# A change to a kernel

A Trainium2 kernel in raw Bass. Each change is traced through the code before it is run; then its result is given, and at the end why.

## The inputs

From the reference program:

~~~python
kernel_name = 'mk_vit_tower_d1_tok_img1024_r4_37e685'
~~~

The reference program's inputs, by name, type and shape:

~~~text
x: float32 [64, 3, 96, 96]
L0_tok_W: float32 [256, 768]
L0_tok_b: float32 [256]
L0_tok_cls_token: float32 [1, 1, 256]
L0_tok_pos_enc: float32 [1, 37, 256]
L0_attn_time_mix_k: float32 [256]
L0_attn_time_mix_v: float32 [256]
L0_attn_time_mix_r: float32 [256]
L0_attn_time_decay: float32 [256]
L0_attn_time_first: float32 [256]
L0_attn_Wk: float32 [256, 256]
L0_attn_Wv: float32 [256, 256]
L0_attn_Wr: float32 [256, 256]
L0_attn_Wo: float32 [256, 256]
L0_attn_ln_w: float32 [256]
L0_attn_ln_b: float32 [256]
L0_ffn_w_gate: float32 [704, 256]
L0_ffn_w_up: float32 [704, 256]
L0_ffn_w_down: float32 [256, 704]
~~~

## The kernel

This version passes the check below.

~~~python
from contextlib import ExitStack
import concourse.bass as bass
from concourse import mybir
F32 = mybir.dt.float32
I32 = mybir.dt.int32
BF16 = mybir.dt.bfloat16
ALU = mybir.AluOpType
ACT = mybir.ActivationFunctionType
AX = mybir.AxisListType
P = 128
IMAGES, CH, SIDE, PATCH = 64, 3, 96, 16
NP = SIDE // PATCH
T = NP * NP + 1
C = 256
KC = C // P
FEAT = CH * PATCH * PATCH
FC = FEAT // P
INNER = 704
IC = -(-INNER // P)
IL = INNER - (IC - 1) * P
BLK = 16
XB, HB = C // BLK, INNER // BLK
GI = 17
GROUPS = -(-IMAGES // GI)
LAST = GROUPS - 1
GI_LAST = IMAGES - LAST * GI
GT = GI * T
GT_LAST = GI_LAST * T
HALF = -(-GI // 2) * T
TILES = -(-GT // P)
PIECES = [(0, 256), (256, 256), (512, 192)]
NPC = len(PIECES)
EPS = 1e-5
BELOW_ONE = 1.0 - 2.0 ** -22
MAGIC = float(2 ** 22)
B_BANKS, A_BANKS = 5, 3
GU_JOBS = 2 * KC * 2
DN_JOBS = 4
B_PRE = GU_JOBS + DN_JOBS
QUADS = [(0, 0), (1, 0), (0, 1), (1, 1)]
def is_first(grp):
    return isinstance(grp, int) and grp == 0
def is_last(grp):
    return isinstance(grp, int) and grp == LAST
def tokens(grp):
    return GT_LAST if is_last(grp) else GT
def tiles(grp):
    return -(-tokens(grp) // P)
def tile(grp, j):
    return min(P, tokens(grp) - P * j)
def halves(grp):
    images = tokens(grp) // T
    cut = -(-images // 2) * T
    return (0, cut), (cut, tokens(grp))
def a_order(last=False):
    order = [("em", 2), ("em", 3), ("zt", 0), ("zt", 1)] + ([] if last else [("em", 4)])
    order += [("zt", 2), ("zt", 3)] + ([] if last else [("zt", 4)])
    order += [(kind, q) for q in range(3) for kind in "rkv"] + [("wo", 0), ("wo", 1)]
    order += [(kind, 3) for kind in "rkv"] + ([] if last else [("em", 0)]) + [("wo", 2), ("wo", 3)]
    return order + ([] if last else [("wo", 4), ("em", 1)])
def b_order(n):
    order = [("xt", 0)]
    for j in range(n + 1):
        order += [("gu", j, p) for p in range(NPC)] if j < n else []
        order += [("ht", j - 1, 0), ("ht", j - 1, 1)] if j >= 1 else []
        order += [("xt", j + 1)] if j + 1 < n else []
        order += [("dn", j - 1)] if j >= 1 else []
    return order
A_JOBS, B_JOBS = len(a_order()), len(b_order(TILES))
assert A_JOBS % A_BANKS == 0 and B_JOBS % B_BANKS == 0
def build(nc, patches, patches_last, w_embed, vectors, w_mix, b, cls_token, pos_enc, w_gate, w_up, w_down, out):
    out_v = out.rearrange("i t c -> (i t) c")
    ctx = ExitStack()
    with ctx:
        def sb(name, shape, dt=F32):
            return ctx.enter_context(nc.sbuf_tensor(name, shape, dt))
        def sem(name):
            return ctx.enter_context(nc.semaphore(name))
        ident = sb("ident", [P, P])
        onehot = sb("onehot", [3 * T, GT], BF16)
        pos_part = sb("pos_part", [T, 3, C], BF16)
        pos_rest = sb("pos_rest", [T, 2, C])
        pos_rows = sb("pos_rows", [3 * T, C], BF16)
        pos = sb("pos", [T, C])
        pos_add = sb("pos_add", [T, C])
        vec = sb("vec", [P, 7, KC])
        one_minus = sb("one_minus", [P, 3, KC])
        decay_sg = sb("decay_sg", [P, KC])
        first_e = sb("first_e", [P, KC])
        decay_t = sb("decay_t", [P, KC, HALF])
        cst = sb("cst", [P, 8])
        mark = sb("mark", [P, 1])
        gu_nat = sb("gu_nat", [P, 2, IC, C])
        dn_nat = sb("dn_nat", [P, KC, INNER])
        w_t = sb("w_t", [P, FC, C])
        att_t = sb("att_t", [P, 4, KC, C])
        gu_t = sb("gu_t", [P, KC, 2 * INNER])
        dn_t = sb("dn_t", [P, IC, C])
        patch_t = sb("patch_t", [P, FC, GT])
        stats1 = sb("stats1", [P, TILES, 6])
        mv1 = sb("mv1", [P, TILES, 2])
        var1 = sb("var1", [P, TILES, 2])
        ln1 = sb("ln1", [P, TILES, 6])
        z = sb("z", [P, TILES, C])
        hu = sb("hu", [P, TILES, C])
        xt = sb("xt", [P, KC, GT])
        mixed = sb("mixed", [P, 3, KC, GT])
        r_sb = sb("r_sb", [P, KC, GT])
        s_sb = sb("s_sb", [P, HALF])
        sk_sb = sb("sk_sb", [P, HALF])
        skv_sb = sb("skv_sb", [P, HALF])
        rkv = sb("rkv", [P, KC, GT])
        h2 = sb("h2", [P, TILES, C])
        stats3 = sb("stats3", [P, TILES, 6])
        mv3 = sb("mv3", [P, TILES, 2])
        ln3 = sb("ln3", [P, TILES, 4])
        u2 = sb("u2", [P, TILES, C])
        q_v = sb("q_v", [P, INNER])
        q_m = sb("q_m", [P, INNER])
        q_max = sb("q_max", [P, HB])
        q_inv = sb("q_inv", [P, HB])
        w_sc = sb("w_sc", [P, HB])
        w_q = sb("w_q", [P, INNER], BF16)
        x_sc = sb("x_sc", [P, TILES, XB])
        x_q = sb("x_q", [P, TILES, C], BF16)
        x_dq = sb("x_dq", [P, TILES, C])
        x_dqt = sb("x_dqt", [P, TILES, KC, P])
        silu = sb("silu", [P, INNER])
        hid = sb("hid", [P, INNER])
        h_sc = sb("h_sc", [P, TILES, HB])
        h_q = sb("h_q", [P, 2, INNER], BF16)
        h_dq = sb("h_dq", [P, 2, INNER])
        h_dqt = sb("h_dqt", [P, 2, IC, P])
        res = sb("res", [P, TILES, C])
        banks = [ctx.enter_context(nc.psum_tensor(f"bank{i}", [P, 512], F32)) for i in range(8)]
        full = [sem(f"bank_full{i}") for i in range(8)]
        free = [sem(f"bank_free{i}") for i in range(8)]
        s_const = sem("constants_made")
        s_par = sem("small_parameters_loaded")
        s_w = sem("embed_weight_loaded")
        s_att = sem("mixing_weights_loaded")
        s_gu = [sem("gate_loaded"), sem("up_loaded")]
        s_dn = sem("down_loaded")
        s_x = sem("images_loaded")
        s_pos3 = sem("position_rows_ready")
        s_x0 = [sem(f"first_patches_loaded{j}") for j in range(TILES)]
        s_u2 = sem("x_normed")
        s_pos = sem("position_table_ready")
        s_vec = sem("vectors_on_channels")
        s_act = sem("decay_and_first_ready")
        s_prep = sem("small_vectors_ready")
        s_wq = sem("weight_quant_step")
        s_wt = sem("weights_transposed")
        s_bn1 = sem("ln1_stats_ready")
        s_ln1 = sem("ln1_step")
        s_z = sem("normed_ready")
        s_hu = sem("residual_ready")
        s_xt = sem("xt_ready")
        s_mix = sem("mix_own_part_ready")
        s_mixed = sem("mixed_ready")
        s_r = sem("receptance_ready")
        s_kv = sem("kv_step")
        s_bn3 = sem("ln3_step_vector")
        s_ln3 = sem("ln3_step_pool")
        s_xq = sem("x_quant_step")
        s_xdq = sem("x_dequantised")
        s_xdqt = sem("x_on_channels")
        s_silu = sem("silu_ready")
        s_hq = sem("h_quant_step")
        s_hdq = sem("h_dequantised")
        s_hdqt = sem("h_on_channels")
        s_out = sem("result_stored")
        def a_bank(grp, kind, i):
            if kind == "em" and i < 2:
                if is_first(grp):
                    return B_BANKS + i, 0
                grp, n = grp - 1, a_order().index((kind, i)) + 2
            else:
                n = a_order(is_last(grp)).index((kind, i)) + 2
            return B_BANKS + n % A_BANKS, grp * (A_JOBS // A_BANKS) + n // A_BANKS
        def b_bank(grp, *job):
            n = B_PRE + b_order(tiles(grp)).index(job)
            return n % B_BANKS, grp * (B_JOBS // B_BANKS) + n // B_BANKS
        def b_pre(n):
            return n % B_BANKS, n // B_BANKS
        CREDIT = TILES
        WQ_STEPS = 9
        XQ_STEPS = 8
        PAIRS = -(-TILES // 2)
        HQ_STEPS = 8
        KV_STEPS = 2
        LN1_STEPS = 4
        LN3_STEPS = 3
        block = ctx.enter_context(nc.Block())
        @block.sync
        def _(sp):
            def load_patches(grp):
                src = patches_last if is_last(grp) else patches[bass.ds(grp, 1), :, :, :].rearrange("o p c n -> p (o c) n")
                sp.dma_start(patch_t[:, :, 0:tokens(grp)], src).then_inc(s_x, 16)
            def store(grp, *js):
                for j in js:
                    bank, used = b_bank(grp, "dn", j)
                    sp.wait_ge(free[bank], used + 1)
                    sp.dma_start(out_v[bass.ds(grp * GT + j * P, tile(grp, j)), :],
                                 res[0:tile(grp, j), j, :]).then_inc(s_out, 16)
            sp.sem_inc(s_out, 16 * CREDIT)
            def load_ffn(m, w):
                sp.dma_start(gu_nat[:, m, 0:IC - 1, :],
                             w[0:(IC - 1) * P, :].rearrange("(i p) c -> p i c", p=P)).then_inc(s_gu[m], 16)
                sp.dma_start(gu_nat[0:IL, m, IC - 1, :], w[(IC - 1) * P:INNER, :]).then_inc(s_gu[m], 16)
            load_ffn(0, w_gate)
            sp.dma_start(w_t[:, :, :], w_embed).then_inc(s_w, 16)
            for j in range(TILES):
                cols = slice(j * P, j * P + tile(0, j))
                sp.dma_start(patch_t[:, :, cols], patches[0, :, :, cols]).then_inc(s_x0[j], 16)
            load_ffn(1, w_up)
            sp.dma_start(att_t[:, :, :, :], w_mix).then_inc(s_att, 16)
            sp.dma_start(dn_nat[:, :, :], w_down.rearrange("(d p) n -> p d n", p=P)).then_inc(s_dn, 16)
            def next_patches(grp, done):
                bank, used = a_bank(done, "em", tiles(done) - 1)
                sp.wait_ge(full[bank], used + 1)
                load_patches(grp)
            next_patches(1, 0)
            with sp.Fori(0, LAST - 2) as g:
                store(g, 0)
                next_patches(g + 2, g + 1)
                store(g, *range(1, TILES))
            store(LAST - 2, 0)
            next_patches(LAST, LAST - 1)
            store(LAST - 2, *range(1, TILES))
            store(LAST - 1, *range(TILES))
            store(LAST, *range(tiles(LAST)))
            sp.wait_ge(s_out, 16 * (CREDIT + TILES * LAST + tiles(LAST)))
        @block.gpsimd
        def _(pool):
            nc.gpsimd.memset(ident[:, :], 0.0).then_inc(s_const, 1)
            nc.gpsimd.memset(onehot[:, :], 0.0).then_inc(s_const, 1)
            pool.wait_ge(s_const, 2)
            nc.gpsimd.affine_select(out=ident[:, :], in_=ident[:, :], compare_op=ALU.not_equal, fill=1.0,
                                    base=0, pattern=[[-1, P]], channel_multiplier=1).then_inc(s_const, 1)
            oh = onehot[:, :].rearrange("p (i t) -> p i t", t=T)
            for part in range(3):
                nc.gpsimd.affine_select(out=oh, in_=oh, compare_op=ALU.not_equal, fill=1.0, base=-part * T,
                                        pattern=[[0, GI], [-1, T]], channel_multiplier=1).then_inc(s_const, 1)
                pool.wait_ge(s_const, 4 + part)
            for i, value in enumerate((-0.5, -0.5, -1.0, 1.0, 1.0, 1.0 + EPS, EPS, EPS * EPS)):
                nc.gpsimd.memset(cst[:, i:i + 1], value).then_inc(s_const, 1)
            pool.wait_ge(s_const, 14)
            def small(out, in0, in1, op, step):
                nc.gpsimd.tensor_tensor(out, in0, in1, op).then_inc(step, 1)
            def ln1_small(grp, j):
                n = tile(grp, j)
                base = (grp * TILES + j) * LN1_STEPS
                neg, one = cst[0:n, 2:3], cst[0:n, 3:4]
                pool.wait_ge(s_bn1, 3 * (grp * TILES + j) + 3)
                small(ln1[0:n, j, 0:2], var1[0:n, j, :], cst[0:n, 0:2], ALU.pow, s_ln1)
                small(ln1[0:n, j, 2:3], mv1[0:n, j, 0:1], neg, ALU.mult, s_ln1)
                pool.wait_ge(s_ln1, base + 2)
                small(ln1[0:n, j, 3:5], ln1[0:n, j, 0:2], ln1[0:n, j, 2:3].broadcast_to([n, 2]), ALU.mult, s_ln1)
                small(ln1[0:n, j, 5:6], ln1[0:n, j, 0:1], one, ALU.add, s_ln1)
            def ln3_small(grp, j):
                n = tile(grp, j)
                pool.wait_ge(s_bn3, 3 * (grp * TILES + j) + 3)
                base = (grp * TILES + j) * LN3_STEPS
                small(ln3[0:n, j, 1:2], ln3[0:n, j, 0:1], cst[0:n, 0:1], ALU.pow, s_ln3)
                small(ln3[0:n, j, 2:3], mv3[0:n, j, 0:1], cst[0:n, 2:3], ALU.mult, s_ln3)
                pool.wait_ge(s_ln3, base + 2)
                small(ln3[0:n, j, 3:4], ln3[0:n, j, 1:2], ln3[0:n, j, 2:3], ALU.mult, s_ln3)
            def blocks(ap):
                return ap.rearrange("p (k e) -> p k e", e=BLK)
            def x_dequant(grp, j):
                n = tile(grp, j)
                pool.wait_ge(s_xq, (grp * PAIRS + j // 2 + 1) * XQ_STEPS)
                nc.gpsimd.tensor_tensor(blocks(x_dq[0:n, j, :]), blocks(x_q[0:n, j, :]),
                                        x_sc[0:n, j, :].unsqueeze(2).broadcast_to([n, XB, BLK]),
                                        ALU.mult).then_inc(s_xdq, 1)
            def h_dequant(grp, j):
                n = tile(grp, j)
                pool.wait_ge(s_hq, (grp * TILES + j + 1) * HQ_STEPS)
                nc.gpsimd.tensor_tensor(blocks(h_dq[0:n, j % 2, :]), blocks(h_q[0:n, j % 2, :]),
                                        h_sc[0:n, j, :].unsqueeze(2).broadcast_to([n, HB, BLK]),
                                        ALU.mult).then_inc(s_hdq, 1)
            def phase(a, b):
                after = None if a is None or is_last(a) else a + 1
                for j in range(TILES + 1):
                    if a is not None and j == 4:
                        ln3_small(a, 0)
                        ln3_small(a, 1)
                    if b is not None and j < tiles(b):
                        h_dequant(b, j)
                    if a is not None:
                        for i in {0: (2, 3), 1: (4,)}.get(j, ()):
                            if i < tiles(a):
                                ln1_small(a, i)
                        if j == 4:
                            if after is not None:
                                ln1_small(after, 0)
                            x_dequant(a, 0)
                            x_dequant(a, 1)
                        if j == 5:
                            for i in range(2, tiles(a)):
                                ln3_small(a, i)
                            if after is not None:
                                ln1_small(after, 1)
                    if b is not None and j < 2:
                        for i in range(2 * j + 2, min(2 * j + 4, tiles(b))):
                            x_dequant(b, i)
            ln1_small(0, 0)
            ln1_small(0, 1)
            phase(0, None)
            with pool.Fori(0, LAST - 1) as g:
                phase(g + 1, g)
            phase(LAST, LAST - 1)
            phase(None, LAST)
        @block.scalar
        def _(act):
            act.dma_start(vec[:, :, :], vectors).then_inc(s_vec, 16)
            act.dma_start(pos[:, :], pos_enc[0, :, :]).then_inc(s_par, 16)
            act.dma_start(pos_add[0:1, :], cls_token[0, :, :]).then_inc(s_par, 16)
            act.dma_start(pos_add[1:T, :], b.rearrange("(a n) -> a n", a=1).broadcast_to([T - 1, C])).then_inc(s_par, 16)
            act.wait_ge(s_pos, 6)
            for part in range(3):
                act.dma_start(pos_rows[part * T:(part + 1) * T, :], pos_part[:, part, :]).then_inc(s_pos3, 16)
            def norm(grp, j):
                n = tile(grp, j)
                bank, used = a_bank(grp, "em", j)
                act.wait_ge(s_ln1, (grp * TILES + j + 1) * LN1_STEPS)
                nc.scalar.activation(z[0:n, j, :], banks[bank][0:n, 0:C], ACT.Identity,
                                     scale=ln1[0:n, j, 1:2], bias=ln1[0:n, j, 4:5]).then_inc(s_z, 1)
                nc.scalar.activation(hu[0:n, j, :], banks[bank][0:n, 0:C], ACT.Identity,
                                     scale=ln1[0:n, j, 5:6], bias=ln1[0:n, j, 3:4]).then_inc(free[bank], 1)
            def affine(grp, j):
                n = tile(grp, j)
                bank, used = a_bank(grp, "zt", j)
                act.wait_ge(full[bank], used + 1)
                nc.scalar.activation(xt[:, 0, j * P:j * P + n], banks[bank][:, 0:n], ACT.Identity,
                                     scale=vec[:, 3, 0:1], bias=vec[:, 4, 0:1]).then_inc(s_xt, 1)
                nc.scalar.activation(xt[:, 1, j * P:j * P + n], banks[bank][:, P:P + n], ACT.Identity,
                                     scale=vec[:, 3, 1:2], bias=vec[:, 4, 1:2]).then_inc(free[bank], 1)
            def own_parts(grp, hf):
                lo, hi = halves(grp)[hf]
                bank, used = a_bank(grp, "zt", min(-(-hi // P), tiles(grp)) - 1)
                act.wait_ge(free[bank], used + 1)
                for m in (2, 0, 1):
                    for k in range(KC):
                        nc.scalar.activation(mixed[:, m, k, lo:hi], xt[:, k, lo:hi], ACT.Copy,
                                             scale=vec[:, m, k:k + 1]).then_inc(s_mix, 1)
            def receptance(grp, i):
                d, hf = QUADS[i]
                lo, hi = halves(grp)[hf]
                bank, used = a_bank(grp, "r", i)
                act.wait_ge(full[bank], used + 1)
                nc.scalar.activation(r_sb[:, d, lo:hi], banks[bank][:, 0:hi - lo], ACT.Tanh,
                                     scale=0.5).then_inc(free[bank], 1)
            def x_norm(grp, j):
                n = tile(grp, j)
                act.wait_ge(s_ln3, (grp * TILES + j + 1) * LN3_STEPS)
                nc.scalar.activation(u2[0:n, j, :], h2[0:n, j, :], ACT.Identity,
                                     scale=ln3[0:n, j, 1:2], bias=ln3[0:n, j, 3:4]).then_inc(s_u2, 1)
            def x_out(grp, j):
                n = tile(grp, j)
                bank, used = b_bank(grp, "xt", j)
                act.wait_ge(full[bank], used + 1)
                nc.scalar.activation(x_dqt[:, j, :, 0:n],
                                     banks[bank][:, 0:KC * P].rearrange("p (k n) -> p k n", k=KC)[:, :, 0:n],
                                     ACT.Copy).then_inc(free[bank], 1)
            def silus(grp, j):
                n = tile(grp, j)
                if not (isinstance(grp, int) and grp == 0 and j == 0):
                    before = (grp, j - 1) if j else (grp - 1, tiles(grp - 1) - 1)
                    bank, used = b_bank(before[0], "gu", before[1], NPC - 1)
                    act.wait_ge(free[bank], used + 1)
                for p, (c0, cn) in enumerate(PIECES):
                    bank, used = b_bank(grp, "gu", j, p)
                    act.wait_ge(full[bank], used + 1)
                    nc.scalar.activation(silu[0:n, c0:c0 + cn], banks[bank][0:n, 0:cn], ACT.Silu).then_inc(s_silu, 1)
            def h_out(grp, j):
                n = tile(grp, j)
                for half in range(2):
                    bank, used = b_bank(grp, "ht", j, half)
                    act.wait_ge(full[bank], used + 1)
                    src = banks[bank][:, 0:3 * P].rearrange("p (k n) -> p k n", k=3)
                    if half == 0:
                        nc.scalar.activation(h_dqt[:, j % 2, 0:3, 0:n], src[:, :, 0:n], ACT.Copy).then_inc(free[bank], 1)
                    else:
                        nc.scalar.activation(h_dqt[:, j % 2, 3:5, 0:n], src[:, 0:2, 0:n], ACT.Copy).then_inc(s_hdqt, 1)
                        nc.scalar.activation(h_dqt[0:IL, j % 2, 5, 0:n], src[0:IL, 2, 0:n], ACT.Copy).then_inc(free[bank], 1)
            def ffn_weights():
                n = 0
                for m in range(2):
                    for k in range(KC):
                        for lo, hi in ((0, 384), (384, INNER)):
                            bank, used = b_pre(n)
                            act.wait_ge(full[bank], used + 1)
                            parts = []
                            for c0, cn in PIECES:
                                s, e = max(lo, c0), min(hi, c0 + cn)
                                if s < e:
                                    parts.append((2 * c0 + m * cn + s - c0, s - lo, e - s))
                            for i, (d0, s0, w) in enumerate(parts):
                                ins = nc.scalar.activation(gu_t[:, k, d0:d0 + w], banks[bank][:, s0:s0 + w], ACT.Copy)
                                ins.then_inc(free[bank] if i == len(parts) - 1 else s_wt, 1)
                            n += 1
                for c0, c1 in ((0, 2), (2, 4), (4, 5), (5, 6)):
                    bank, used = b_pre(n)
                    act.wait_ge(full[bank], used + 1)
                    rows = IL if c1 == IC else P
                    nc.scalar.activation(dn_t[0:rows, c0:c1, :].rearrange("p c n -> p (c n)"),
                                         banks[bank][0:rows, 0:(c1 - c0) * C], ACT.Copy).then_inc(free[bank], 1)
                    n += 1
            def phase(a, b):
                after = None if a is None or is_last(a) else a + 1
                for j in range(TILES + 1):
                    if b is not None and j < tiles(b):
                        silus(b, j)
                    if a is not None:
                        if j == 1:
                            affine(a, 0)
                            affine(a, 1)
                        if j in (3, 4):
                            receptance(a, 1 if j == 3 else 3)
                    if b is not None:
                        if 1 <= j <= tiles(b):
                            h_out(b, j - 1)
                        if j + 1 < tiles(b):
                            x_out(b, j + 1)
                    if a is not None:
                        if j == 0:
                            norm(a, 2)
                            norm(a, 3)
                        if j == 1:
                            affine(a, 2)
                            own_parts(a, 0)
                            if tiles(a) > 4:
                                norm(a, 4)
                        if j == 2:
                            affine(a, 3)
                            if tiles(a) > 4:
                                affine(a, 4)
                            receptance(a, 0)
                            own_parts(a, 1)
                        if j == 3:
                            receptance(a, 2)
                            x_norm(a, 0)
                            x_norm(a, 1)
                        if j == 4 and after is not None:
                            norm(after, 0)
                        if j == 5:
                            x_norm(a, 2)
                            x_norm(a, 3)
                            if b is not None:
                                x_out(a, 0)
                            if after is not None:
                                norm(after, 1)
                            if tiles(a) > 4:
                                x_norm(a, 4)
                            if b is None:
                                ffn_weights()
                                x_out(a, 0)
            act.wait_ge(s_vec, 16)
            nc.scalar.activation(decay_sg[:, :], vec[:, 5, :], ACT.Sigmoid).then_inc(s_act, 1)
            nc.scalar.activation(first_e[:, :], vec[:, 6, :], ACT.Exp).then_inc(s_act, 1)
            norm(0, 0)
            norm(0, 1)
            phase(0, None)
            with act.Fori(0, LAST - 1) as g:
                phase(g + 1, g)
            phase(LAST, LAST - 1)
            phase(None, LAST)
        @block.vector
        def _(dve):
            dve.wait_ge(s_par, 48)
            nc.vector.tensor_tensor(pos[:, :], pos[:, :], pos_add[:, :], ALU.add).then_inc(s_pos, 1)
            left = pos[:, :]
            for part in range(3):
                dve.wait_ge(s_pos, 1 + 2 * part)
                nc.vector.tensor_copy(pos_part[:, part, :], left).then_inc(s_pos, 1)
                dve.wait_ge(s_pos, 2 + 2 * part)
                if part < 2:
                    nc.vector.tensor_tensor(pos_rest[:, part, :], left, pos_part[:, part, :],
                                            ALU.subtract).then_inc(s_pos, 1)
                    left = pos_rest[:, part, :]
            nc.vector.memset(decay_t[:, :, :], 0.0).then_inc(s_prep, 1)
            dve.wait_ge(s_vec, 16)
            nc.vector.tensor_scalar(one_minus[:, :, :], vec[:, 0:3, :], -1.0, 1.0, ALU.mult, ALU.add).then_inc(s_prep, 1)
            dve.wait_ge(s_act, 1)
            dve.wait_ge(s_prep, 1)
            for k in range(KC):
                dt = decay_t[:, k, :].rearrange("p (i t) -> p i t", t=T)[:, :, 1:T]
                nc.vector.tensor_scalar(dt, dt, decay_sg[:, k:k + 1], None, ALU.add).then_inc(s_prep, 1)
            dve.wait_ge(s_act, 2)
            dve.wait_ge(s_prep, 4)
            def blocks(ap):
                return ap.rearrange("p (k e) -> p k e", e=BLK)
            def grid(src, n, nb, scale, step, base):
                w = nb * BLK
                v, m = q_v[0:n, 0:w], q_m[0:n, 0:w]
                vb, mx, inv = blocks(v), q_max[0:n, 0:nb], q_inv[0:n, 0:nb]
                nc.vector.tensor_reduce(mx, blocks(src), AX.X, ALU.max, apply_absolute_value=True).then_inc(step, 1)
                dve.wait_ge(step, base + 1)
                nc.vector.tensor_scalar(scale, mx, 1.0 / 6.0, 1e-12, ALU.mult, ALU.max).then_inc(step, 1)
                dve.wait_ge(step, base + 2)
                nc.vector.reciprocal(inv, scale).then_inc(step, 1)
                dve.wait_ge(step, base + 3)
                nc.vector.scalar_tensor_tensor(vb, blocks(src), BELOW_ONE, inv.unsqueeze(2).broadcast_to([n, nb, BLK]),
                                               ALU.mult, ALU.mult).then_inc(step, 1)
                dve.wait_ge(step, base + 4)
                mi = m.bitcast(I32)
                nc.vector.tensor_scalar(mi, v.bitcast(I32), 0x7F800000, 0x00400000,
                                        ALU.bitwise_and, ALU.bitwise_or).then_inc(step, 1)
                dve.wait_ge(step, base + 5)
                nc.vector.tensor_scalar(m, m, 1.5, MAGIC, ALU.max, ALU.mult).then_inc(step, 1)
                dve.wait_ge(step, base + 6)
                nc.vector.tensor_tensor(v, v, m, ALU.add).then_inc(step, 1)
            def grid_end(n, nb, out_q, step, base):
                w = nb * BLK
                dve.wait_ge(step, base + 7)
                nc.vector.tensor_tensor(out_q, q_v[0:n, 0:w], q_m[0:n, 0:w], ALU.subtract).then_inc(step, 1)
            def weight_quant(i):
                m, u = divmod(i, 4)
                if m < 2:
                    dve.wait_ge(s_gu[m], 32)
                    i0, i1 = ((0, 2), (2, 4), (4, 5), (5, 6))[u]
                    n, nb = (IL if u == 3 else P), (i1 - i0) * XB
                    src = gu_nat[0:n, m, i0:i1, :].rearrange("p i c -> p (i c)")
                else:
                    dve.wait_ge(s_dn, 16)
                    n, nb = P, HB
                    src = dn_nat[:, u, :]
                w = nb * BLK
                base = i * WQ_STEPS
                if i:
                    dve.wait_ge(s_wq, base)
                grid(src, n, nb, w_sc[0:n, 0:nb], s_wq, base)
                grid_end(n, nb, w_q[0:n, 0:w], s_wq, base)
                dve.wait_ge(s_wq, base + 8)
                nc.vector.tensor_tensor(blocks(src), blocks(w_q[0:n, 0:w]),
                                        w_sc[0:n, 0:nb].unsqueeze(2).broadcast_to([n, nb, BLK]),
                                        ALU.mult).then_inc(s_wq, 1)
            def stats1_(grp, j):
                n = tile(grp, j)
                bank, used = a_bank(grp, "em", j)
                dve.wait_ge(full[bank], used + 1)
                nc.vector.bn_stats(stats1[0:n, j, :], banks[bank][0:n, 0:C]).then_inc(s_bn1, 1)
                base = 3 * (grp * TILES + j)
                dve.wait_ge(s_bn1, base + 1)
                nc.vector.memset(mark[:, :], 0.0)
                nc.vector.bn_aggr(mv1[0:n, j, :], stats1[0:n, j, :]).then_inc(s_bn1, 1)
                dve.wait_ge(s_bn1, base + 2)
                nc.vector.scalar_tensor_tensor(var1[0:n, j, :], cst[0:n, 4:6], mv1[0:n, j, 1:2], cst[0:n, 6:8],
                                               ALU.mult, ALU.add).then_inc(s_bn1, 1)
            def mix(grp, hf):
                lo, hi = halves(grp)[hf]
                for i, m in enumerate((2, 0, 1)):
                    for k in range(KC):
                        dve.wait_ge(s_mix, grp * 12 + hf * 6 + i * KC + k + 1)
                        own = mixed[:, m, k, lo:hi].rearrange("p (i t) -> p i t", t=T)[:, :, 1:T]
                        prev = xt[:, k, lo:hi].rearrange("p (i t) -> p i t", t=T)[:, :, 0:T - 1]
                        nc.vector.scalar_tensor_tensor(own, prev, one_minus[:, m, k:k + 1], own,
                                                       ALU.mult, ALU.add).then_inc(s_mixed, 1)
            def kv(grp, i):
                d, hf = QUADS[i]
                lo, hi = halves(grp)[hf]
                kb, ku = a_bank(grp, "k", i)
                vb, vu = a_bank(grp, "v", i)
                rb, ru = a_bank(grp, "r", i)
                base = (grp * 4 + i) * KV_STEPS
                w = hi - lo
                K, V = banks[kb][:, 0:w], banks[vb][:, 0:w]
                dve.wait_ge(full[kb], ku + 1)
                nc.vector.tensor_tensor_scan(s_sb[:, 0:w], decay_t[:, d, 0:w], K, 0.0,
                                             ALU.mult, ALU.add).then_inc(s_kv, 1)
                dve.wait_ge(s_kv, base + 1)
                nc.vector.scalar_tensor_tensor(sk_sb[:, 0:w], s_sb[:, 0:w], first_e[:, d:d + 1], K,
                                               ALU.mult, ALU.add).then_inc(free[kb], 1)
                dve.wait_ge(free[kb], ku + 1)
                dve.wait_ge(full[vb], vu + 1)
                nc.vector.scalar_tensor_tensor(skv_sb[:, 0:w], sk_sb[:, 0:w], 0.5, V,
                                               ALU.mult, ALU.mult).then_inc(free[vb], 1)
                dve.wait_ge(free[vb], vu + 1)
                dve.wait_ge(free[rb], ru + 1)
                nc.vector.scalar_tensor_tensor(rkv[:, d, lo:hi], r_sb[:, d, lo:hi], 1.0, skv_sb[:, 0:w],
                                               ALU.add, ALU.mult).then_inc(s_kv, 1)
            def add_mixing(grp, j):
                n = tile(grp, j)
                bank, used = a_bank(grp, "wo", j)
                base = 3 * (grp * TILES + j)
                hb, hu_ = a_bank(grp, "em", j)
                dve.wait_ge(free[hb], hu_ + 1)
                if j == TILES - 1 and not is_first(grp):
                    rb, ru = b_bank(grp - 1, "dn", j)
                    dve.wait_ge(free[rb], ru + 1)
                dve.wait_ge(full[bank], used + 1)
                nc.vector.tensor_tensor(h2[0:n, j, :], banks[bank][0:n, 0:C], hu[0:n, j, :], ALU.add).then_inc(free[bank], 1)
                dve.wait_ge(free[bank], used + 1)
                nc.vector.bn_stats(stats3[0:n, j, :], h2[0:n, j, :]).then_inc(s_bn3, 1)
                dve.wait_ge(s_bn3, base + 1)
                nc.vector.memset(mark[:, :], 0.0)
                nc.vector.bn_aggr(mv3[0:n, j, :], stats3[0:n, j, :]).then_inc(s_bn3, 1)
                dve.wait_ge(s_bn3, base + 2)
                nc.vector.tensor_scalar(ln3[0:n, j, 0:1], mv3[0:n, j, 1:2], EPS, None, ALU.add).then_inc(s_bn3, 1)
            def x_quant(grp, pair):
                j0 = 2 * pair
                k = min(2, tiles(grp) - j0)
                n = P if k == 2 else tile(grp, j0)
                base = (grp * PAIRS + pair) * XQ_STEPS
                dve.wait_ge(s_u2, grp * TILES + j0 + k)
                grid(u2[0:n, j0:j0 + k, :].rearrange("p j c -> p (j c)"), n, k * XB,
                     x_sc[0:n, j0:j0 + k, :].rearrange("p j b -> p (j b)"), s_xq, base)
                grid_end(n, k * XB, x_q[0:n, j0:j0 + k, :].rearrange("p j c -> p (j c)"), s_xq, base)
                dve.wait_ge(s_xq, base + 8)
            def hidden(grp, j):
                n = tile(grp, j)
                for p, (c0, cn) in enumerate(PIECES):
                    bank, used = b_bank(grp, "gu", j, p)
                    dve.wait_ge(s_silu, NPC * (grp * TILES + j) + p + 1)
                    nc.vector.tensor_tensor(hid[0:n, c0:c0 + cn], banks[bank][0:n, cn:2 * cn],
                                            silu[0:n, c0:c0 + cn], ALU.mult).then_inc(free[bank], 1)
                dve.wait_ge(free[bank], used + 1)
            def h_quant(grp, j):
                n = tile(grp, j)
                base = (grp * TILES + j) * HQ_STEPS
                grid(hid[0:n, :], n, HB, h_sc[0:n, j, :], s_hq, base)
                grid_end(n, HB, h_q[0:n, j % 2, :], s_hq, base)
                dve.wait_ge(s_hq, base + 8)
            def result(grp, j):
                n = tile(grp, j)
                bank, used = b_bank(grp, "dn", j)
                if j == 0:
                    dve.wait_ge(s_out, (grp + 1) * (16 * TILES))
                dve.wait_ge(full[bank], used + 1)
                nc.vector.tensor_tensor(res[0:n, j, :], banks[bank][0:n, 0:C], h2[0:n, j, :], ALU.add).then_inc(free[bank], 1)
            WEIGHT_PARTS = (3, 4, 5, 6, 8, 9, 10)
            def phase(a, b):
                after = None if a is None or is_last(a) else a + 1
                for j in range(TILES + 1):
                    if b is not None and j < tiles(b):
                        hidden(b, j)
                        h_quant(b, j)
                    if a is not None:
                        if j == 0:
                            stats1_(a, 2)
                            stats1_(a, 3)
                        if j == 1 and tiles(a) > 4:
                            stats1_(a, 4)
                        if j == 2:
                            kv(a, 0)
                        if j == 3:
                            kv(a, 1)
                        if j == 4:
                            kv(a, 3)
                            if after is not None:
                                stats1_(after, 0)
                        if j == 5:
                            add_mixing(a, 2)
                            add_mixing(a, 3)
                    if b is not None:
                        if j < 2 and 2 * j + 2 < tiles(b):
                            x_quant(b, j + 1)
                        if 1 <= j <= tiles(b):
                            result(b, j - 1)
                    if a is not None:
                        if j == 1:
                            mix(a, 0)
                        if j == 2:
                            mix(a, 1)
                        if j == 3:
                            kv(a, 2)
                            add_mixing(a, 0)
                            add_mixing(a, 1)
                        if j == 4:
                            x_quant(a, 0)
                        if j == 5:
                            if tiles(a) > 4:
                                add_mixing(a, 4)
                            if after is not None:
                                stats1_(after, 1)
                    if b is None:
                        for i in range(WEIGHT_PARTS[j], WEIGHT_PARTS[j + 1]):
                            weight_quant(i)
            weight_quant(0)
            stats1_(0, 0)
            stats1_(0, 1)
            for i in range(1, WEIGHT_PARTS[0]):
                weight_quant(i)
            phase(0, None)
            with dve.Fori(0, LAST - 1) as g:
                phase(g + 1, g)
            phase(LAST, LAST - 1)
            phase(None, LAST)
        @block.tensor
        def _(pe):
            def take(job):
                bank, used = job
                if not (isinstance(used, int) and used == 0):
                    pe.wait_ge(free[bank], used)
                return banks[bank], full[bank]
            def embed(grp, j):
                n = tile(grp, j)
                if j == 0:
                    if is_first(grp):
                        pe.wait_ge(s_const, 14)
                        pe.wait_ge(s_pos3, 48)
                        pe.wait_ge(s_w, 16)
                    else:
                        pe.wait_ge(s_x, grp * 16)
                if is_first(grp):
                    pe.wait_ge(s_x0[j], 16)
                ps, done = take(a_bank(grp, "em", j))
                nc.tensor.matmul(ps[0:n, 0:C], onehot[:, j * P:j * P + n], pos_rows[:, :], start=True, stop=False)
                for c in range(FC):
                    last = nc.tensor.matmul(ps[0:n, 0:C], patch_t[:, c, j * P:j * P + n], w_t[:, c, :],
                                            start=False, stop=(c == FC - 1))
                last.then_inc(done, 1)
            def z_turn(grp, j):
                n = tile(grp, j)
                pe.wait_ge(s_z, grp * TILES + j + 1)
                ps, done = take(a_bank(grp, "zt", j))
                for k in range(KC):
                    last = nc.tensor.transpose(ps[:, k * P:k * P + n], z[0:n, j, k * P:(k + 1) * P], ident[0:n, 0:n])
                last.then_inc(done, 1)
            def project(grp, i):
                d, hf = QUADS[i]
                lo, hi = halves(grp)[hf]
                for n, (kind, m) in enumerate((("r", 2), ("k", 0), ("v", 1))):
                    pe.wait_ge(s_mixed, grp * 12 + hf * 6 + KC * (n + 1))
                    ps, done = take(a_bank(grp, kind, i))
                    for k in range(KC):
                        last = nc.tensor.matmul(ps[:, 0:hi - lo], att_t[:, m, k, d * P:(d + 1) * P],
                                                mixed[:, m, k, lo:hi], start=(k == 0), stop=(k == KC - 1))
                    last.then_inc(done, 1)
            def mix_out(grp, j):
                n = tile(grp, j)
                need = 2 if j * P + n <= halves(grp)[0][1] else 4
                pe.wait_ge(s_kv, (grp * 4 + need) * KV_STEPS)
                ps, done = take(a_bank(grp, "wo", j))
                for k in range(KC):
                    last = nc.tensor.matmul(ps[0:n, 0:C], rkv[:, k, j * P:j * P + n], att_t[:, 3, k, :],
                                            start=(k == 0), stop=(k == KC - 1))
                last.then_inc(done, 1)
            def x_turn(grp, j):
                n = tile(grp, j)
                pe.wait_ge(s_xdq, grp * TILES + j + 1)
                ps, done = take(b_bank(grp, "xt", j))
                for k in range(KC):
                    last = nc.tensor.transpose(ps[:, k * P:k * P + n], x_dq[0:n, j, k * P:(k + 1) * P], ident[0:n, 0:n])
                last.then_inc(done, 1)
            def gate_up(grp, j):
                n = tile(grp, j)
                bank, used = b_bank(grp, "xt", j)
                pe.wait_ge(free[bank], used + 1)
                for p, (c0, cn) in enumerate(PIECES):
                    ps, done = take(b_bank(grp, "gu", j, p))
                    for k in range(KC):
                        last = nc.tensor.matmul(ps[0:n, 0:2 * cn], x_dqt[:, j, k, 0:n], gu_t[:, k, 2 * c0:2 * (c0 + cn)],
                                                start=(k == 0), stop=(k == KC - 1))
                    last.then_inc(done, 1)
            def h_turn(grp, j):
                n = tile(grp, j)
                pe.wait_ge(s_hdq, grp * TILES + j + 1)
                for half in range(2):
                    ps, done = take(b_bank(grp, "ht", j, half))
                    for k in range(3):
                        c = 3 * half + k
                        rows = IL if c == IC - 1 else P
                        last = nc.tensor.transpose(ps[0:rows, k * P:k * P + n], h_dq[0:n, j % 2, c * P:c * P + rows],
                                                   ident[0:n, 0:n])
                    last.then_inc(done, 1)
            def down(grp, j):
                n = tile(grp, j)
                for half in range(2):
                    bank, used = b_bank(grp, "ht", j, half)
                    pe.wait_ge(free[bank], used + 1)
                ps, done = take(b_bank(grp, "dn", j))
                for c in range(IC):
                    rows = IL if c == IC - 1 else P
                    last = nc.tensor.matmul(ps[0:n, 0:C], h_dqt[0:rows, j % 2, c, 0:n], dn_t[0:rows, c, :],
                                            start=(c == 0), stop=(c == IC - 1))
                last.then_inc(done, 1)
            def ffn_weights():
                n = 0
                for m in range(2):
                    pe.wait_ge(s_wq, (4 * m + 4) * WQ_STEPS)
                    for k in range(KC):
                        for i0, i1 in ((0, 3), (3, IC)):
                            ps, done = take(b_pre(n))
                            for i in range(i0, i1):
                                rows = IL if i == IC - 1 else P
                                last = nc.tensor.transpose(ps[:, (i - i0) * P:(i - i0) * P + rows],
                                                           gu_nat[0:rows, m, i, k * P:(k + 1) * P],
                                                           ident[0:rows, 0:rows])
                            last.then_inc(done, 1)
                            n += 1
                pe.wait_ge(s_wq, 10 * WQ_STEPS)
                for c0, c1 in ((0, 2), (2, 4), (4, 5), (5, 6)):
                    ps, done = take(b_pre(n))
                    for c in range(c0, c1):
                        rows = IL if c == IC - 1 else P
                        for d in range(KC):
                            last = nc.tensor.transpose(ps[0:rows, (c - c0) * C + d * P:(c - c0) * C + (d + 1) * P],
                                                       dn_nat[:, d, c * P:c * P + rows], ident[:, :])
                    last.then_inc(done, 1)
                    n += 1
            def phase(a, b):
                after = None if a is None or is_last(a) else a + 1
                for j in range(TILES + 1):
                    if b is not None and j < tiles(b):
                        gate_up(b, j)
                    if a is not None:
                        if j == 1:
                            z_turn(a, 0)
                            z_turn(a, 1)
                        if j == 3:
                            project(a, 1)
                        if j == 4:
                            project(a, 3)
                    if b is not None:
                        if 1 <= j <= tiles(b):
                            h_turn(b, j - 1)
                        if j + 1 < tiles(b):
                            x_turn(b, j + 1)
                    if a is not None:
                        if j == 0:
                            embed(a, 2)
                            embed(a, 3)
                        if j == 1:
                            if tiles(a) > 4:
                                embed(a, 4)
                            z_turn(a, 2)
                        if j == 2:
                            z_turn(a, 3)
                            if tiles(a) > 4:
                                z_turn(a, 4)
                            if b is None:
                                pe.wait_ge(s_att, 16)
                            project(a, 0)
                        if j == 5:
                            mix_out(a, 2)
                            mix_out(a, 3)
                    if b is not None and 1 <= j <= tiles(b):
                        down(b, j - 1)
                    if a is not None:
                        if j == 3:
                            project(a, 2)
                            mix_out(a, 0)
                            mix_out(a, 1)
                        if j == 4 and after is not None:
                            embed(after, 0)
                        if j == 5:
                            if tiles(a) > 4:
                                mix_out(a, 4)
                            if b is not None:
                                x_turn(a, 0)
                            if after is not None:
                                embed(after, 1)
                            if b is None:
                                ffn_weights()
                                x_turn(a, 0)
            embed(0, 0)
            embed(0, 1)
            phase(0, None)
            with pe.Fori(0, LAST - 1) as g:
                phase(g + 1, g)
            phase(LAST, LAST - 1)
            phase(None, LAST)
def _layout(inputs):
    import numpy as np
    def on_contraction(w):
        return w.T.reshape(-1, P, w.shape[0]).transpose(1, 0, 2)
    x = inputs["x"].reshape(IMAGES, CH, NP, PATCH, NP, PATCH).transpose(1, 3, 5, 0, 2, 4)
    x = x.reshape(FC, P, IMAGES, NP * NP)
    patches = np.zeros((P, FC, IMAGES, T), x.dtype)
    patches[:, :, :, 1:] = x.transpose(1, 0, 2, 3)
    whole = patches[:, :, :LAST * GI].reshape(P, FC, LAST, GT).transpose(2, 0, 1, 3)
    att = {n: inputs["L0_attn_" + n] for n in ("time_mix_k", "time_mix_v", "time_mix_r", "ln_w", "ln_b",
                                               "time_decay", "time_first", "Wk", "Wv", "Wr", "Wo")}
    return {
        "patches": whole,
        "patches_last": patches[:, :, LAST * GI:].reshape(P, FC, GT_LAST),
        "w_embed": on_contraction(inputs["L0_tok_W"]),
        "vectors": np.stack([v.reshape(KC, P) for v in list(att.values())[:7]]).transpose(2, 0, 1),
        "w_mix": np.stack([on_contraction(w) for w in list(att.values())[7:]], axis=1),
        "b": inputs["L0_tok_b"], "cls_token": inputs["L0_tok_cls_token"], "pos_enc": inputs["L0_tok_pos_enc"],
        "w_gate": inputs["L0_ffn_w_gate"], "w_up": inputs["L0_ffn_w_up"], "w_down": inputs["L0_ffn_w_down"],
    }
def kernel(**inputs):
    import numpy as _np
    import concourse.bacc as _bacc
    from concourse import mybir as _mybir
    from concourse.bass_utils import run_bass_kernel_spmd as _run
    nc = _bacc.Bacc("TRN2", target_bir_lowering=False, num_devices=1)
    arrays, args = {}, []
    for name, a in _layout({k: _np.asarray(v) for k, v in inputs.items()}).items():
        a = _np.ascontiguousarray(a)
        arrays[f"in_{name}"] = a
        args.append(nc.dram_tensor(f"in_{name}", a.shape, _mybir.dt.from_np(a.dtype), kind="ExternalInput").ap())
    out = nc.dram_tensor("out", (64, 37, 256), _mybir.dt.float32, kind="ExternalOutput").ap()
    build(nc, *args, out)
    r = _run(nc, [arrays], core_ids=[0])
    return r.results[0]["out"]
~~~

## The check

Each version is built for the chip and then run in the instruction-level simulator with its race detector on. The run must end, and the outputs must be finite and agree with the reference within bounds. A version can fail by a data race, a semaphore race, a deadlock, NaN or inf, wrong values, a read of memory that it has not written, or a refusal by the build. The simulator fills memory that was never written with NaN and refuses most reads of bytes that still belong to an earlier tile.

## Change 1, to the kernel above

~~~diff
--- before.py
+++ after.py
@@ -817,8 +817,6 @@
                     if b is not None:
                         if 1 <= j <= tiles(b):
                             h_turn(b, j - 1)
-                        if j + 1 < tiles(b):
-                            x_turn(b, j + 1)
                     if a is not None:
                         if j == 0:
                             embed(a, 2)
@@ -837,8 +835,11 @@
                         if j == 5:
                             mix_out(a, 2)
                             mix_out(a, 3)
-                    if b is not None and 1 <= j <= tiles(b):
-                        down(b, j - 1)
+                    if b is not None:
+                        if j + 1 < tiles(b):
+                            x_turn(b, j + 1)
+                        if 1 <= j <= tiles(b):
+                            down(b, j - 1)
                     if a is not None:
                         if j == 3:
                             project(a, 2)
~~~

### Trace

1. The diff has two hunks, both in the tensor engine's `phase`.
   - Hunk 1 removes `if j + 1 < tiles(b): x_turn(b, j + 1)` from its place after `h_turn(b, j - 1)`.
   - Hunk 2 puts the same call after the `a` block (`embed`, `z_turn`, `project(a, 0)`, `mix_out(a, 2)`, `mix_out(a, 3)`), just before `down(b, j - 1)`.
   - It touches the issue time of the "xt" jobs on banks 0-4, their `full`/`free` semaphores, and the waits on `s_xdq`. No shape or index changes.

2. Does the ring of banks 0-4 still match `b_order`? For j=2 that list gives gu(2,0..2), ht(1,0), ht(1,1), xt 3, dn 1. The changed PE stream gives gate_up(b,2), h_turn(b,1), `a` work, x_turn(b,3), down(b,1). The `a` work uses banks 5-7 only, so the order within banks 0-4 is unchanged. This closes.

3. `x_out(b, j + 1)` on the scalar engine keeps its early place, before its second `a` block, and begins with `act.wait_ge(full[bank], used + 1)`. The Trainium skill's architecture page says each engine runs its own instruction stream and synchronizes through semaphores. So the question at each j is whether the PE work now ahead of x_turn needs scalar work that follows x_out.

4. Sizes: GT = 17*37 = 629, TILES = 5, GROUPS = 4, LAST = 3. `a_order()` has 27 entries, so each A bank has 9 uses per group. The first phase with both parts is phase(1, 0), trip g=0 of the `Fori`. phase(0, None) has b None, so no x_turn moves there.

5. j=0, a=1: embed(1,2) has n=2, bank 7, used 9; embed(1,3) has n=3, bank 5, used 10. Their earlier users are wo 3 and wo 4 of group 0, freed by `add_mixing` at j=5 of the previous vector phase. Nothing here depends on x_out(0,1). This closes.

6. j=1: embed(1,4) has n=6, bank 5, used 11, and needs norm(1,3), which the scalar engine runs at j=0. z_turn(1,2) has n=7, bank 6, used 11, and needs affine(1,0), which comes before h_out and x_out at j=1. It also needs `s_z` from norm(1,2) at j=0. This closes as well.

7. j=2: PE runs gate_up(0,2), h_turn(0,1), z_turn(1,3), z_turn(1,4), project(1,0), and only then x_turn(0,3).
   - z_turn(1,3): n=8, bank 7, used 11; needs affine(1,1), done at j=1.
   - z_turn(1,4): n=9, bank 5, used 12; needs norm(1,4), at the end of j=1.
   - project "r": index 8, n=10, bank 6, used 12; needs affine(1,2), done at j=1.
   - project "k": index 9, n=11, bank 7, used 9+3 = 12. `take` issues `pe.wait_ge(free[bank], used)`, that is free[7] >= 12.

8. Who brings free[7] to 12? Group 0 gives 9 (n = 2, 5, ..., 26). Group 1 adds norm(1,2) for 10, affine(1,1) for 11, and affine(1,3), releasing zt 3 at n=8, for 12. No other job on the bank can supply the twelfth increment.

9. Where is affine(1,3)? In the scalar phase at j=2 the order is `silus(b, j)`, `h_out(b, 1)`, `x_out(b, 3)`, and afterwards `affine(a, 3)`. Here 3 < tiles(0) = 5, so x_out(0,3) is emitted. The Trainium skill's PSUM page says the ScalarE queue is strict FIFO, so affine(1,3) cannot pass the waiting x_out.

10. Could x_out(0,3) be met without x_turn(0,3)? xt 3 is index 17, n = 12+17 = 29, bank 4, used 5; the wait is full[4] >= 6. Bank 4's jobs are n = 4, 9, 14, 19, 24, 29, so five increments precede and the sixth is x_turn(0,3) itself. On PE that matmul stream stands behind the wait for free[7] >= 12.

11. The cycle is complete: PE waits for free[7] from affine(1,3); the scalar engine waits for full[4] from x_turn(0,3). Before the change x_turn stood ahead of project(a,0), so the scalar wait could be met. The project "v" job (n=12, bank 5, needing affine(1,4)) would be caught the same way.

12. Remaining places: j=3 and j=4 are never reached. The moved transposes keep their operands and their `s_xdq` wait, so no new race shows earlier. Steps 5 and 6 found the stream sound until j=2. The forecast is a hang in the first combined phase, certain on every schedule because each wait has only one possible supplier.

Verdict before the run: it deadlocks (chance of passing: 2 in 100).

### Result

The version deadlocked.

~~~text
DeadlockException: Deadlock detected!
simulate(): machine quiescent with 18 timeline(s) still parked — deadlock:
  Core 0: PE waits for ACT, ACT waits for PE.
  The program has branches, so an instruction said to be still to come may never run.
  Core 0: PE is stuck at I-2856 (Matmult, kernel.py:729): bank_free7 (Sem115) is 11 and must be >= 12. ACT I-628 (Activation, kernel.py:330) adds 1 on each pass of its loop, and ACT is stuck in that loop at I-696; 16 more instructions would add to it.
  Core 0: ACT is stuck at I-696 (Activation, kernel.py:364): bank_full4 (Sem104) is 5 and must be >= 6. PE I-2707 (Matmult, kernel.py:755) adds 1 on each pass of it
~~~

## Trying a fix

Steps 7 to 11 found this fault: PE's `bank_free7` at 11 of 12 is the project "k" wait, and ACT's `bank_full4` at 5 of 6 is `x_out(0, 3)`. Moving `x_out` behind the scalar `a` block supplies `affine(a, 3)` first and keeps the late `x_turn`.

~~~diff
--- before.py
+++ after.py
@@ -423,6 +423,4 @@
                         if 1 <= j <= tiles(b):
                             h_out(b, j - 1)
-                        if j + 1 < tiles(b):
-                            x_out(b, j + 1)
                     if a is not None:
                         if j == 0:
@@ -458,4 +456,6 @@
                                 ffn_weights()
                                 x_out(a, 0)
+                    if b is not None and j + 1 < tiles(b):
+                        x_out(b, j + 1)
             act.wait_ge(s_vec, 16)
             nc.scalar.activation(decay_sg[:, :], vec[:, 5, :], ACT.Sigmoid).then_inc(s_act, 1)
~~~

At j=2 both affines now precede `x_out(b, 3)`, so project gets banks 7 and 5 and PE reaches `x_turn`. The new risk is j=3, where `x_norm(a, 0)` and `x_norm(a, 1)` precede `x_out(b, 4)`. Their statistics need `down(b, 2)`, `project(a, 2)` and `mix_out`, all ahead of `gate_up(b, 4)`, and `ln3_small` precedes `h_dequant(b, 4)`. That closes. Counts per bank are unchanged, so a pass is expected. Chance of passing: 93 in 100.

The patched version passed the check.

The patched version passed, which confirms the cure and the forecast; it was not run on a chip. The call moved at every j, and no run tested each place alone. The cycle needs only `affine(a, 3)` and `affine(a, 4)` ahead at j=2, so `receptance`, `own_parts` and the j=3 `x_norm` calls are ordered more tightly than the cure requires. The change's late `x_turn` is kept whole.

## Why change 1 failed

The deciding rule comes from the code's waits plus the Trainium skill's PSUM and TensorE pages: ScalarE's queue is strict FIFO, and TensorE moves only LDWEIGHTS ahead while matmuls stay in program order. By those rules a chip would hang too; not run.

The trace in hindsight. The forecast was right. Steps 8 to 11 decided it and hold: they rest on the one remaining supplier of each wait and the in-order scalar queue between them. The result settles the question in step 3 and bears out steps 5 and 6, since PE got through j=0 and j=1. The "v" job in step 11 would have closed a like cycle but was not reached; in the patched version `affine(a, 4)` also precedes `x_out`.

To carry over. When a producer is moved later in one engine's stream, list what the work it now follows waits for, and check whether an in-order engine that supplies it, directly or through other engines, is first held at the moved producer's consumer.
